# A change to a kernel

A Trainium2 kernel in raw Bass. Each change is traced through the code before it is run; then its result is given, and at the end why.

## The inputs

From the reference program:

~~~python
kernel_name = 'mk_vit_tower_d1_tok_img1024_r4_2910c6'
~~~

The reference program's inputs, by name, type and shape:

~~~text
x: float32 [32, 512, 256, 4]
L0_tok_weight: float32 [256, 4]
L0_tok_weighted_sum: float32 [256, 256]
L0_attn_Wq: float32 [256, 256]
L0_attn_bq: float32 [256]
L0_attn_Wk: float32 [256, 256]
L0_attn_bk: float32 [256]
L0_attn_Wv: float32 [256, 256]
L0_attn_bv: float32 [256]
L0_attn_Wo: float32 [256, 256]
L0_attn_bo: float32 [256]
L0_attn_Wpk: float32 [256, 256]
L0_attn_bpk: float32 [256]
L0_attn_Wpq: float32 [256, 256]
L0_attn_bpq: float32 [256]
L0_attn_rel_emb: float32 [128, 256]
L0_attn_ln_g: float32 [256]
L0_attn_ln_b: float32 [256]
L0_ffn_router_w: float32 [256, 8]
L0_ffn_router_b: float32 [8]
L0_ffn_w1: float32 [8, 256, 1024]
L0_ffn_b1: float32 [8, 1024]
L0_ffn_w2: float32 [8, 1024, 256]
L0_ffn_b2: float32 [8, 256]
~~~

## The kernel

This version passes the check below. Parts that the changes do not touch are left out, as marked.

~~~python
from contextlib import ExitStack
import numpy as np
import concourse.bass as bass
from concourse import mybir
F32 = mybir.dt.float32
BF16 = mybir.dt.bfloat16
I32 = mybir.dt.int32
U32 = mybir.dt.uint32
ALU = mybir.AluOpType
ACT = mybir.ActivationFunctionType
AX = mybir.AxisListType
P = 128
S = 512
H = 256
ND = 4
NH = 16
HD = H // NH
QT = S // P
# ... lines 19 to 23 left out
TOPK = 512
FC = DFF // P
CT = TOPK // P
# ... lines 27 to 29 left out
TW = 2 * TLOW
PITCH = 4 * P
NEAR = 3 * P
AHEAD = 4
SLOTS = 6
SIDE_A = (0, 0, 1, 0, 2, 1)
SIDE_B = (0, 1, 0, 2, 0, 1)
ST = SLOTS * HD
PLAIN = 3
# ... lines 39 to 43 left out
SH = 2
SR = 4
GH = 4
NG = NH // GH
# ... lines 48 to 50 left out
XG = H + NE
BITS = 30
def after(eng, sem, count):
    if not isinstance(count, int) or count > 0:
        eng.wait_ge(sem, count)
# ... lines 56 to 107 left out
def project(nc, io, B, ctx, sem, passed, d_tab, d_plain, d_stack, d_kterm, d_v, d_h):
# ... lines 109 to 123 left out
    with ExitStack() as tctx:
# ... lines 125 to 139 left out
        rest = tsb("rest", [P, 2, HC, TW])
# ... lines 141 to 169 left out
        with nc.Block() as block:
# ... lines 171 to 191 left out
            def _(dve):
# ... lines 193 to 209 left out
                step(nc.vector.tensor_tensor(rel[:], rel[:], lnb[:], ALU.add))
# ... lines 211 to 214 left out
                step(nc.vector.tensor_tensor(pos[:], t_pos[:], bp[:], ALU.add))
# ... lines 216 to 219 left out
                step(nc.vector.tensor_tensor(rest[:], tab, parts[:, :, :, 0], ALU.subtract))
                step(nc.vector.tensor_copy(parts[:, :, :, 1], rest[:]))
                step(nc.vector.tensor_tensor(rest[:], rest[:], parts[:, :, :, 1], ALU.subtract))
                step(nc.vector.tensor_copy(parts[:, :, :, 2], rest[:]))
                for side in range(2):
                    step(nc.vector.tensor_tensor(qk_bias[:, 2 + side], qk_bias[:, 1],
                                                 consts[:, 0, :, side], ALU.add))
# ... lines 227 to 289 left out
    (h_done, h_kept, st_done, mo_done, ve_done, rs_done, xn_done, turn_done, turnA, turnD,
     qk_done, qk_kept, t_done, t_kept, low_done, mid_done, parts_done, v_done, v_kept,
     v_const) = (sem("p_" + n) for n in (
         "h_done", "h_kept", "st_done", "mo_done", "ve_done", "rs_done", "xn_done", "turn_done",
         "turnA", "turnD", "qk_done", "qk_kept", "t_done", "t_kept", "low_done", "mid_done",
# ... lines 295 to 301 left out
    with nc.Block() as block:
# ... lines 303 to 331 left out
        def _(pe):
# ... lines 333 to 342 left out
            def turn(n):
                after(pe, xn_done, n + 1)
                after(pe, turnA, n)
                after(pe, turnD, n)
                for c in range(HC):
                    for t in range(QT):
                        mm = pe.transpose(m_turn[:, c, t * P:(t + 1) * P], xn[:, t, c * P:(c + 1) * P], ident[:])
                    mm.then_inc(turn_done, 1)
            def project_qk(n, m):
                if m == 0:
                    after(pe, turnA, n + 1)
                    after(pe, turnD, n + 1)
# ... lines 355 to 366 left out
            def project_v(n):
                for half in range(2):
                    after(pe, v_kept, 2 * n + half)
                    for t in range(2):
                        at = (2 * half + t) * P
                        for c in range(HC):
                            mm = pe.matmul(m_v[:, t], xnT[:, c, at:at + P], wv[:, c], start=(c == 0),
# ... lines 374 to 394 left out
        def _(act):
            def keep_h(n, i, u, half):
                if half == 0 and not (isinstance(n, int) and n < 2):
                    after(act, h_out[u], 16 * i)
                    after(act, xn_done, n - 1)
                after(act, h_done, 2 * n + half + 1)
                nc.scalar.activation(h_sb[:, u, 2 * half:2 * half + 2], m_h[:, 2 * half:2 * half + 2],
                                     ACT.Identity).then_inc(h_kept, 1)
            def keep_turned(n):
                after(act, turn_done, HC * n + 1)
                nc.scalar.activation(xnT[:, 0], m_turn[:, 0], ACT.Identity).then_inc(turnA, 1)
            def keep_qk(n, i, u, m):
# ... lines 407 to 414 left out
                if m < HC:
                    nc.scalar.activation(full_q[:, c], src, ACT.Identity, bias=qk_bias[:, 0, c:c + 1])
                    ins = nc.scalar.activation(part_q[:, u, 0, c], src, ACT.Identity,
                                               bias=qk_bias[:, 0, c:c + 1])
                else:
                    for out in (full_k[:, c], part_k[:, u, 0, c]):
                        nc.scalar.activation(out[:, 0:S], src, ACT.Identity, bias=qk_bias[:, 2, c:c + 1])
                        ins = nc.scalar.activation(out[:, S:], src[:, 0:KW - S], ACT.Identity,
                                                   bias=qk_bias[:, 3, c:c + 1])
                ins.then_inc(qk_kept, 1)
            def keep_terms(n):
# ... lines 426 to 428 left out
                nc.scalar.activation(full_t[:], m_t[:], ACT.Identity, bias=kterm_bias[:])
                nc.scalar.activation(part_t[:, 0], m_t[:], ACT.Identity, bias=kterm_bias[:]).then_inc(t_kept, 1)
# ... lines 431 to 448 left out
        def _(pool):
# ... lines 450 to 453 left out
            def lower(n, u, m):
# ... lines 455 to 457 left out
                left, full, part = ((rest_q[:, c], full_q[:, c], part_q[:, u, 0, c]) if m < HC else
                                    (rest_k[:, c], full_k[:, c], part_k[:, u, 0, c]))
                nc.gpsimd.tensor_tensor(left, full, part, ALU.subtract).then_inc(low_done, 1)
# ... lines 461 to 473 left out
        def _(dve):
            def moments_of(n, u, half):
                for t in (2 * half, 2 * half + 1):
                    after(dve, h_kept, 2 * n + half + 1)
# ... lines 478 to 484 left out
            def norm(n, u):
                after(dve, rs_done, n + 1)
                after(dve, turn_done, HC * n)
                for t in range(QT):
                    ins = nc.vector.tensor_scalar(xn[:, t], h_sb[:, u, t], moments[:, t, 0:1], rstd[:, t:t + 1],
                                                  ALU.subtract, ALU.mult)
                ins.then_inc(xn_done, 1)
            def keep_turned(n):
                after(dve, turn_done, HC * n + 2)
                nc.vector.tensor_copy(xnT[:, 1], m_turn[:, 1]).then_inc(turnD, 1)
            def keep_v(n, half):
                after(dve, v_done, 2 * n + half + 1)
                if half == 0:
                    after(dve, v_out, 16 * n)
                nc.vector.tensor_tensor(
                    v_sb[:, 2 * half:2 * half + 2, :, 0:HD],
                    m_v[:].rearrange("p t (h d) -> p t h d", d=HD),
                    bv_row[:].rearrange("p (h d) -> p h d", d=HD).unsqueeze(1).to_broadcast([P, 2, NH, HD]),
                    ALU.add).then_inc(v_kept, 1)
            def split(n, u, m):
                c = m % HC
                after(dve, low_done, (CH + 1) * n + m + 1)
                if m < HC:
                    a, mid, low = rest_q[:, c], part_q[:, u, 1, c], part_q[:, u, 2, c]
                elif m < CH:
                    a, mid, low = rest_k[:, c], part_k[:, u, 1, c], part_k[:, u, 2, c]
                else:
                    a, mid, low = full_t[:], part_t[:, 1], part_t[:, 2]
                nc.vector.tensor_copy(mid, a).then_inc(mid_done, 1)
                after(dve, mid_done, (CH + 1) * n + m + 1)
                nc.vector.tensor_tensor(low, a, mid, ALU.subtract).then_inc(parts_done, 1)
            def batch(n, u, more):
                keep_turned(n)
                split(n, u, 0)
                split(n, u, 1)
                if more:
                    moments_of(n + 1, 1 - u, 0)
                split(n, u, 2)
                if more:
                    moments_of(n + 1, 1 - u, 1)
                    spread_of(n + 1)
                keep_v(n, 0)
                if more:
                    norm(n + 1, 1 - u)
                keep_v(n, 1)
                split(n, u, 3)
                split(n, u, CH)
            dve.wait_ge(v_const, 1)
            moments_of(0, 0, 0)
            moments_of(0, 0, 1)
            spread_of(0)
            norm(0, 0)
            def body(i, last):
                batch(2 * i, 0, True)
                batch(2 * i + 1, 1, not last)
            peeled(dve, pairs, body)
def attend(nc, io, B, ctx, sem, passed, d_tab, d_plain, d_stack, d_kterm, d_v, d_skew, d_ctx):
    def sb(name, shape, dt=F32):
        return ctx.enter_context(nc.sbuf_tensor("a_" + name, shape, dt))
    def ps(name, shape):
        return ctx.enter_context(nc.psum_tensor("a_ps_" + name, shape, F32))
    ident = sb("ident", [P, P])
    past = sb("past", [P, 2, P])
    tabs = sb("tabs", [ST + 3 + PLAIN, 2, NH, TW], BF16)
    stack = sb("stack", [ST + 3 + PLAIN, SR, SH, SW], BF16)
    skew_in = sb("skew_in", [P, 2, 2, QT, TW])
    bias = sb("bias", [P, AHEAD, 2, QT, S])
    beyond = sb("beyond", [P, 2, 2, QT - 1, P])
    scored = sb("scored", [P, 2, QT, S])
    top_of = sb("top_of", [P, 2, QT])
    shift = sb("shift", [P, 2, QT])
    probs = sb("probs", [P, 2, QT, S])
    probsT = sb("probsT", [P, QT, S])
    values = sb("values", [P, 2, QT, NH // 2, VROW])
    ctx_sb = sb("ctx_sb", [P, 2, S])
    m_tab = ps("m_tab", [P, 2, 2, TW])
    m_s = ps("m_s", [P, 2, S])
    m_t = ps("m_t", [P, 2, S])
    m_ctx = ps("m_ctx", [P, S])
    const_in, zeroed, zeroed_p, zero_out = (sem("a_" + n) for n in ("const_in", "zeroed", "zeroed_p", "zero_out"))
    stack_in = [sem(f"a_stack_in{u}") for u in range(SR)]
# ... lines 566 to 574 stand in the diff
    READS = 6
    TURN = 2
    scratch = d_skew.tensor
    plane = P * PITCH
# ... lines 579 to 584 stand in the diff
            sp.dma_start(ident[:], io["ident"]).then_inc(const_in, 16)
            sp.dma_start(past[:], io["past"]).then_inc(const_in, 16)
            for w in range(2):
                for j in range(SLOTS):
                    part = (SIDE_B if w == 0 else SIDE_A)[j]
                    sp.dma_start(tabs[j * HD:(j + 1) * HD, w],
                                 d_tab[w, part].rearrange("(h d) x -> d h x", d=HD)).then_inc(const_in, 16)
            sp.wait_ge(zeroed_p, 2)
            sp.dma_start(tabs[ST + 3:, 1], d_plain).then_inc(const_in, 16)
            def load_stack(b, g):
                u = g % SR
                for j in range(SLOTS):
                    sp.dma_start(stack[j * HD:(j + 1) * HD, u],
                                 d_stack[b, j, g * SH * HD:(g + 1) * SH * HD].rearrange("(h d) x -> d h x", d=HD)
                                 ).then_inc(stack_in[u], 16)
                sp.dma_start(stack[ST:ST + 3, u, :, S:], d_kterm[b, :, g * SH:(g + 1) * SH]
                             ).then_inc(stack_in[u], 16)
            def load_values(b, half):
                sp.dma_start(values[:, half],
                             d_v[b].rearrange("(t p) x -> p t x", p=P)[
                                 :, :, half * NH // 2 * VROW:(half + 1) * NH // 2 * VROW]
                             .rearrange("p t (h r) -> p t h r", r=VROW)).then_inc(values_in[half], 16)
            def write_tables(n, hh):
                u, slot = hh % 2, hh % RING
                for kept in (tab_c, tab_p):
                    settled(sp, kept, 2 * (n + 1), passed)
                sp.dma_start(d_skew[slot].rearrange("w t p x -> p (w t) x")[:, :, FIRST:FIRST + TW],
                             skew_in[:, u].rearrange("p w t x -> p (w t) x")).then_inc(skew_out[u], 16)
            def read_tables(n, b, hh):
                u, v, slot = hh % 2, hh % AHEAD, hh % RING
                settled(sp, skew_out[u], 16 * (NH // 2 * b + hh // 2 + 1), passed)
                settled(sp, s_kept, QT * (n - AHEAD + 1), passed)
                for w in range(2):
# ... lines 618 to 625 stand in the diff
                        sp.dma_start(bass.AP(tile.tensor, tile.offset + p0 * row + at + x0,
                                             [[row, p1 - p0], [to, 2], [1, x1 - x0]]),
                                     bass.AP(scratch, base + skip + p0 * (PITCH - 1) + x0,
                                             [[PITCH - 1, p1 - p0], [step, 2], [1, x1 - x0]])
                                     ).then_inc(bias_in[v], 16)
            def store_ctx(b, g):
                settled(sp, ctx_kept, NG * b + g + 1, passed)
                to = d_ctx[b, g] if g >= 0 else d_ctx[b - 1, NG - 1]
                sp.dma_start(to, ctx_sb[:, g % 2]).then_inc(ctx_out, 16)
            sp.wait_ge(zeroed_p, 4)
            load_stack(0, 0)
            sp.wait_ge(zeroed, 1)
            for slot in range(RING):
                rows = d_skew[slot].rearrange("w t p x -> p (w t) x")
                for a in (0, FIRST + TW):
                    sp.dma_start(rows[:, :, a:a + P], scored[:, 0, 0:2].rearrange("p a (t x) -> p (a t) x", x=P)
                                 ).then_inc(zero_out, 16)
            for g in range(1, SR - 1):
# ... lines 644 to 651 stand in the diff
                if m >= LEAD - NEXT:
                    read_tables(m - LEAD + NEXT, 0, m - LEAD + NEXT)
            def body(b, last):
                for hh in range(NH):
                    n = NH * b + hh
                    if not (last and hh + NEXT >= NH):
                        m = hh + NEXT
                        read_tables(n + NEXT, b + m // NH, m % NH)
                    if hh % SH == 0:
                        g = hh // SH + SR - 1
                        if not (last and g >= NS):
                            settled(sp, s_done, QT * n, passed)
                            load_stack(b + g // NS, g % NS)
                    if not (last and hh + LEAD >= NH):
                        write_tables(n + LEAD, (hh + LEAD) % NH)
                    if hh == TURN and not early(b, hh, NH):
                        settled(sp, pv_done, n - TURN, passed)
                        load_values(b, 1)
                    if hh == NH // 2 + TURN and not last:
                        settled(sp, pv_done, n - TURN, passed)
                        load_values(b + 1, 0)
                    if hh % GH == TURN and not early(b, hh, GH):
                        store_ctx(b, hh // GH - 1)
            peeled(sp, B, body)
            store_ctx(B - 1, NG - 1)
            sp.wait_ge(ctx_out, 16 * NG * B)
# ... lines 678 to 684 stand in the diff
                u = hh % 2
                after(pool, filled, 2 * (n - 1))
                for w, kept in ((0, tab_c), (1, tab_p)):
                    after(pool, kept, 2 * (n + 1))
                    high = skew_in[:, u, w, 1:QT, 0:1] if w == 0 else skew_in[:, u, w, 0:QT - 1, TW - 1:TW]
                    nc.gpsimd.tensor_tensor(beyond[:, u, w], past[:, w].unsqueeze(1).to_broadcast([P, QT - 1, P]),
                                            high.to_broadcast([P, QT - 1, P]), ALU.mult).then_inc(beyond_done, 1)
            def fill(n, b, hh):
                u, v = hh % 2, hh % AHEAD
                after(pool, bias_in[v], 16 * READS * (NH // AHEAD * b + hh // AHEAD + 1))
                after(pool, beyond_done, 2 * (n + 1))
                for w in range(2):
                    tile = bias[:, v, w, 0]
                    block_of = bass.AP(tile.tensor, tile.offset + (S if w == 0 else P),
                                       [list(tile.ap[0]), [S + P, QT - 1], [1, P]])
                    nc.gpsimd.tensor_tensor(block_of, block_of, beyond[:, u, w], ALU.add).then_inc(filled, 1)
            for m in range(LEAD):
                if m >= LEAD - NEXT:
                    fill(m - LEAD + NEXT, 0, m - LEAD + NEXT)
                constants(m, m)
            def body(b, last):
                for hh in range(NH):
                    n = NH * b + hh
                    if not (last and hh + NEXT >= NH):
                        fill(n + NEXT, b + (hh + NEXT) // NH, (hh + NEXT) % NH)
                    if not (last and hh + LEAD >= NH):
                        constants(n + LEAD, (hh + LEAD) % NH)
            peeled(pool, B, body)
        @block.tensor
        def _(pe):
            def tables(n, b, hh, part):
                g, w, half = hh // SH, part % 2, part // 2
                if hh % SH == 0 and part == 0:
                    after(pe, stack_in[g % SR], 16 * STACKS * (NS // SR * b + g // SR + 1))
                after(pe, (tab_c, tab_p)[w], 2 * n + half)
                for k in range(2):
                    at = (S if w else 0) + (2 * half + k) * P
                    rows = ST + 3 + PLAIN if w else ST
                    mm = pe.matmul(m_tab[:, w, k], stack[0:rows, g % SR, hh % SH, at:at + P], tabs[0:rows, w, hh],
                                   start=True, stop=True)
                mm.then_inc(tab_done, 1)
# ... lines 726 to 731 stand in the diff
                q = row[:, t * P:(t + 1) * P]
                far = max(0, t - 1) * P
                if far:
                    pe.matmul(bank[:, 0:far], q, row[:, 2 * S:2 * S + far], start=True, stop=False,
                              skip_group_check=True)
                pe.matmul(bank[:, far:], q, row[:, S + far:2 * S], start=not far, stop=False,
                          skip_group_check=True)
                near = [k for k in range(QT) if abs(k - t) <= 1]
                for k in near:
                    mm = pe.matmul(bank[:, k * P:(k + 1) * P], bias[:, hh % AHEAD, 1, k, t * P:(t + 1) * P],
                                   ident[:], start=False, stop=(k == near[-1]), is_transpose=True,
                                   skip_group_check=True)
                mm.then_inc(s_done, 1)
            def turn(n, hh, k):
                if k == 0:
                    after(pe, exp_done, QT * (n + 1))
                after(pe, (turnA, turnD)[k % 2], 2 * n + k // 2)
                for t in range(QT):
                    mm = pe.transpose(m_t[:, k % 2, t * P:(t + 1) * P], probs[:, hh % 2, t, k * P:(k + 1) * P],
                                      ident[:])
                mm.then_inc(turn_done, 1)
            def context(n, b, hh, k):
                half, j = hh // (NH // 2), hh % GH
                if k == 0 and hh % (NH // 2) == 0:
                    after(pe, values_in[half], 16 * (b + 1))
                if k == 0 and j == 0:
                    after(pe, ctx_kept, NG * b + hh // GH)
                after(pe, (turnA, turnD)[k % 2], 2 * n + k // 2 + 1)
                mm = pe.matmul(m_ctx[j * CROW:j * CROW + VROW], values[:, half, k, hh % (NH // 2)],
                               probsT[:, k], start=(k == 0), stop=(k == QT - 1))
                if k == QT - 1:
                    mm.then_inc(pv_done, 1)
            def turned(n, b, hh):
                for k in range(QT):
                    turn(n, hh, k)
                    if k:
                        context(n, b, hh, k - 1)
                context(n, b, hh, QT - 1)
            pe.wait_ge(const_in, 16 * (3 + 2 * SLOTS))
            pe.wait_ge(zeroed_p, 4)
            for m in range(LEAD):
                for part in range(4):
                    tables(m, 0, m, part)
            def body(b, last):
                for hh in range(NH):
                    n, m = NH * b + hh, hh + LEAD
                    old = not early(b, hh, TURN)
                    behind = (n - TURN, b - 1 if hh < TURN else b, (hh - TURN) % NH)
                    for t in range(QT):
                        scores(n, hh, t)
                        if t == 0 and not early(b, hh, TURN + 1):
                            at = hh - TURN - 1
                            context(n - TURN - 1, b - 1 if at < 0 else b, at % NH, QT - 1)
                        if old:
                            turn(behind[0], behind[2], t)
                        if t < 2 and not (last and m >= NH):
                            for part in (2 * t, 2 * t + 1):
                                tables(n + LEAD, b + m // NH, m % NH, part)
                        if old and t:
                            context(*behind, t - 1)
            peeled(pe, B, body)
            context(HEADS - TURN - 1, B - 1, NH - TURN - 1, QT - 1)
            for lag in range(TURN, 0, -1):
                turned(HEADS - lag, B - 1, NH - lag)
        @block.scalar
        def _(act):
            def keep_tables(n, hh, half):
                u = hh % 2
                after(act, tab_done, 4 * n + 2 * half + 1)
                if half == 0:
                    wait_tables(act, skew_out, n, hh)
# ... lines 803 to 808 stand in the diff
                    after(act, shifted, n + 1)
                    after(act, turn_done, QT * (n - 1))
                nc.scalar.activation(probs[:, u, t], scored[:, u, t], ACT.Exp, bias=shift[:, u, t:t + 1],
                                     scale=SCALE).then_inc(exp_done, 1)
            def keep_turned(n, k):
                after(act, turn_done, QT * n + k + 1)
                after(act, pv_done, n)
                nc.scalar.activation(probsT[:, k], m_t[:, 0], ACT.Identity).then_inc(turnA, 1)
            def keep_context(n, b, hh):
                g = hh // GH
                after(act, pv_done, n + 1)
                after(act, ctx_out, 16 * (NG * b + g))
                nc.scalar.activation(ctx_sb[:, g % 2], m_ctx[:], ACT.Identity).then_inc(ctx_kept, 1)
# ... lines 822 to 832 stand in the diff
                            at = hh - TURN - 1
                            keep_context(n - TURN - 1, b - 1 if at < 0 else b, at % NH)
                        if old and t % 2 == 0:
                            keep_turned(n - TURN, t)
                        if t < 2 and not (last and m >= NH):
                            keep_tables(n + LEAD, m % NH, t)
            peeled(act, B, body)
            for t in range(QT):
                exponent(HEADS - 1, NH - 1, t)
            for lag in range(TURN, 0, -1):
                keep_turned(HEADS - lag, 0)
                keep_turned(HEADS - lag, 2)
            keep_context(HEADS - 1, B - 1, NH - 1)
        @block.vector
        def _(dve):
            nc.vector.memset(tabs[ST:, 1], 0.0).then_inc(zeroed_p, 1)
            nc.vector.memset(m_ctx[:], 0.0).then_inc(zeroed_p, 1)
# ... lines 850 to 855 stand in the diff
                if half == 0:
# ... lines 857 to 866 stand in the diff
                                               -3.0e38, ALU.add, ALU.max, top_of[:, u, t:t + 1]
                                               ).then_inc(s_kept, 1)
            def shift_of(n, hh):
                u = hh % 2
                after(dve, s_kept, QT * (n + 1))
                nc.vector.tensor_scalar(shift[:, u], top_of[:, u], -SCALE, None, ALU.mult).then_inc(shifted, 1)
            def keep_turned(n, k):
                after(dve, turn_done, QT * n + k + 1)
                after(dve, pv_done, n)
                nc.vector.tensor_copy(probsT[:, k], m_t[:, 1]).then_inc(turnD, 1)
# ... lines 877 to 887 stand in the diff
                            keep_turned(n - TURN, t)
                        if t < 2 and not (last and m >= NH):
                            keep_tables(n + LEAD, m % NH, t)
            peeled(dve, B, body)
            for lag in range(TURN, 0, -1):
                keep_turned(HEADS - lag, 1)
                keep_turned(HEADS - lag, 3)
def wait_tables(eng, skew_out, n, hh):
    if not (isinstance(n, int) and n < 2):
        eng.wait_ge(skew_out[hh % 2], 8 * (n - hh % 2))
def output(nc, io, B, ctx, sem, passed, scores, d_h, d_ctx, d_share, d_xg):
    def sb(name, shape, dt=F32):
        return ctx.enter_context(nc.sbuf_tensor("o_" + name, shape, dt))
    def ps(name, shape):
        return ctx.enter_context(nc.psum_tensor("o_ps_" + name, shape, F32))
    ident, wo = sb("ident", [P, P]), sb("wo", [P, HC, H])
    bo_row, wr, br_row = sb("bo_row", [P, H]), sb("wr", [P, HC, NE]), sb("br_row", [P, NE])
    minus_half = sb("minus_half", [P, QT])
    h_in, h_new = sb("h_in", [P, 2, QT, H]), sb("h_new", [P, 2, QT, H])
    c_in, shares = sb("c_in", [P, 2, HC, S]), sb("shares", [P, 2, HC, S])
    ctxn = sb("ctxn", [P, 2, HC, S])
    stats, moments = sb("stats", [P, QT, 6]), sb("moments", [P, QT, 2])
    var_eps, rstd = sb("var_eps", [P, QT]), sb("rstd", [P, QT])
    xg, xT = sb("xg", [P, 2, QT, XG]), sb("xT", [P, HC, S])
    logits, expd = sb("logits", [P, QT, NE]), sb("expd", [P, QT, NE])
    top_of, total, share = sb("top_of", [P, QT]), sb("total", [P, QT]), sb("share", [P, QT])
    m_o, m_turn, m_r = ps("m_o", [P, 2, QT, H]), ps("m_turn", [P, HC, S]), ps("m_r", [P, QT, NE])
    rows = min(P, B * NH)
    each = B * NH // rows
    assert rows >= 2 * NH
    sums = sb("sums", [rows, each, S])
    const_in, half_set = sem("o_const_in"), sem("o_half_set")
    sums_in, inverted = sem("o_sums_in"), sem("o_inverted")
    sums_out = [sem(f"o_sums_out{u}") for u in range(2)]
    batch_in = [sem(f"o_batch_in{u}") for u in range(2)]
    h_stored = [sem(f"o_h_stored{u}") for u in range(2)]
    xg_stored = [sem(f"o_xg_stored{u}") for u in range(2)]
    (scaled, o_done, h_added, h_done, st_done, mo_done, ve_done, rs_done, xn_done, turn_done,
     turned, r_done, soft, exp_done, xg_done) = (sem("o_" + n) for n in (
         "scaled", "o_done", "h_added", "h_done", "st_done", "mo_done", "ve_done", "rs_done",
         "xn_done", "turn_done", "turned", "r_done", "soft", "exp_done", "xg_done"))
    consts = [(ident[:], io["ident"]), (wo[:], io["Wo"].rearrange("(c p) o -> p c o", p=P)),
              (bo_row[:], io["bo"].partition_broadcast(P)),
              (wr[:], io["router_w"].rearrange("(c p) o -> p c o", p=P)),
              (br_row[:], io["router_b"].partition_broadcast(P))]
    LOADS = 1 + 2 * HC
    SOFT = 6
    pairs = B // 2
    with nc.Block() as block:
        @block.sync
        def _(sp):
            first = d_ctx[0, 0, HD]
            for e in range(each):
                sp.dma_start(sums[:, e], bass.AP(first.tensor, first.offset + e * rows * CROW * S,
                                                 [[CROW * S, rows], [1, S]])).then_inc(sums_in, 16)
            for dst, src in consts:
                sp.dma_start(dst, src).then_inc(const_in, 16)
            def load_inputs(n, u):
                sp.dma_start(h_in[:, u], d_h[n].rearrange("(t p) o -> p t o", p=P)).then_inc(batch_in[u], 16)
                for c in range(HC):
                    at = d_ctx[n, c * (NG // HC)]
                    sp.dma_start(c_in[:, u, c], bass.AP(at.tensor, at.offset,
                                                        [[CROW * S, NH // HC], [S, HD], [1, S]])
                                 ).then_inc(batch_in[u], 16)
            def load_shares(n, u):
                for c in range(HC):
                    of = d_share[n, c * (NH // HC)]
                    sp.dma_start(shares[:, u, c], bass.AP(of.tensor, of.offset, [[S, NH // HC], [0, HD], [1, S]])
                                 ).then_inc(batch_in[u], 16)
            for u in range(2):
                load_inputs(u, u)
            for e in range(each):
                sp.wait_ge(inverted, e + 1)
                sp.dma_start(d_share.rearrange("b h s -> (b h) s")[e * rows:(e + 1) * rows], sums[:, e]
                             ).then_inc(sums_out[min(e, 1)], 16)
                if e == 0:
                    sp.wait_ge(sums_out[0], 16)
                    for u in range(2):
                        load_shares(u, u)
            if each > 1:
# ... lines 968 to 989 left out
        def _(pool):
# ... lines 991 to 997 left out
            def add_bias(n, u):
                nc.gpsimd.tensor_tensor(h_in[:, u], h_in[:, u], bo_row[:].unsqueeze(1).to_broadcast([P, QT, H]),
                                        ALU.add).then_inc(h_added, 1)
# ... lines 1001 to 1018 left out
        def _(pe):
# ... lines 1020 to 1027 left out
            def turn(n, u):
                after(pe, xn_done, n + 1)
                after(pe, turned, HC * n)
                for c in range(HC):
# ... lines 1032 to 1034 left out
                    mm.then_inc(turn_done, 1)
# ... lines 1036 to 1055 left out
        def _(act):
            def body(i, last):
                for u in range(2):
                    n = 2 * i + u
                    for c in range(HC):
                        after(act, turn_done, HC * n + c + 1)
                        after(act, r_done, n)
                        nc.scalar.activation(xT[:, c], m_turn[:, c], ACT.Identity).then_inc(turned, 1)
                    after(act, soft, SOFT * n + 3)
                    nc.scalar.activation(expd[:], logits[:], ACT.Exp).then_inc(exp_done, 1)
            peeled(act, pairs, body)
        @block.vector
        def _(dve):
# ... lines 1069 to 1072 left out
            def moments_of(n, i, u):
# ... lines 1074 to 1076 left out
                nc.vector.tensor_tensor(h_new[:, u], m_o[:, u], h_in[:, u], ALU.add).then_inc(h_done, 1)
# ... lines 1078 to 1092 left out
            def soft_scores(n, u):
# ... lines 1094 to 1097 left out
                step(nc.vector.tensor_tensor(logits[:], m_r[:], br_row[:].unsqueeze(1).to_broadcast([P, QT, NE]),
                                             ALU.add), 1)
# ... lines 1100 to 1102 left out
                after(dve, exp_done, n + 1)
                step(nc.vector.tensor_reduce(total[:], expd[:], AX.X, ALU.add), 4)
# ... lines 1105 to 1107 left out
                step(nc.vector.tensor_tensor(scores[:, :, bass.ts(n, QT)].rearrange("p e t -> p t e"), expd[:],
# ... lines 1109 to 1119 left out
def choose(nc, io, NT, ctx, sem, passed, scores, chosen, d_scores, d_floor, load_expert):
# ... lines 1121 to 1125 left out
    before = sb("before", [P, P], BF16)
# ... lines 1127 to 1160 left out
    with nc.Block() as block:
# ... lines 1162 to 1200 left out
        def _(dve):
# ... lines 1202 to 1217 left out
            with dve.Fori(0, BITS, 1) as r:
# ... lines 1219 to 1222 left out
                chain(nc.vector.tensor_scalar(marks[:], spread[:], trial[:].bitcast(F32), 0.0, ALU.is_ge, ALU.add,
# ... lines 1224 to 1229 left out
            step(nc.vector.tensor_scalar(marks[:], spread[:], pair[:, 0:1], 0.0, ALU.is_gt, ALU.add,
                                         accum_out=held[:]))
            dve.wait_ge(c_pe, BITS + 1)
            step(nc.vector.tensor_scalar(pair[:, 1:2], m_count[:], -1.0, float(TOPK), ALU.mult, ALU.add))
# ... lines 1234 to 1239 left out
            def ranks():
# ... lines 1241 to 1244 left out
                step(nc.vector.tensor_tensor_scan(flat(rank), flat(restart), flat(run), 0.0, ALU.mult, ALU.add))
                step(nc.vector.tensor_tensor(flat(rank), flat(rank), flat(run), ALU.subtract))
                step(nc.vector.tensor_tensor(flat(rank), flat(rank), below, ALU.add))
# ... lines 1248 to 1251 left out
            step(nc.vector.tensor_tensor(mask[:], sel[:], above[:], ALU.add))
            dve.wait_ge(c_pe, BITS + 3)
            ranks()
            step(nc.vector.tensor_tensor(sel[:], sel[:], above[:], ALU.add))
            step(nc.vector.scalar_tensor_tensor(rank[:], rank[:], 1.0, sel[:], ALU.add, ALU.mult))
# ... lines 1257 to 1278 left out
            step(nc.vector.scalar_tensor_tensor(index[:], m_list[:, :, 0], float(P), index[:], ALU.mult, ALU.add))
# ... lines 1280 to 1282 left out
def experts(nc, io, T, ctx, sem, passed, chosen, d_xg, w1, w2, b2, w_in, load_expert):
# ... lines 1284 to 1290 left out
    rows, rowsT = sb("rows", [P, 2, CT, XG]), sb("rowsT", [P, HC, TOPK])
# ... lines 1292 to 1296 left out
    (picked, gated, turn_done, turnA, turnD, one_done, one_kept, two_done, two_kept, ready, added) = (
        sem("e_" + n) for n in ("picked", "gated", "turn_done", "turnA", "turnD", "one_done", "one_kept",
# ... lines 1299 to 1301 left out
    with nc.Block() as block:
# ... lines 1303 to 1313 left out
        def _(pool):
            def gather(e, i, u):
                settled(pool, picked, e + 1, passed)
                for c in range(CT):
                    nc.gpsimd.indirect_dma_start(
                        out=rows[:, u, c], out_offset=None, in_=d_xg,
                        in_offset=bass.IndirectOffsetOnAxis(ap=index[:, u, c:c + 1], axis=0)
                    ).then_inc(rows_in[u], 16)
            def add_to_out(e, u):
                for c in range(CT):
                    settled(pool, ready, CT * e + c + 1, passed)
                    nc.gpsimd.indirect_dma_start(
                        out=out_rows, out_offset=bass.IndirectOffsetOnAxis(ap=index[:, u, c:c + 1], axis=0),
                        in_=result[:, u, c], in_offset=None, compute_op=ALU.add).then_inc(added, 16)
# ... lines 1328 to 1337 left out
        def _(pe):
            pe.wait_ge(const_in, 32)
            def turn(e, i, u):
                after(pe, rows_in[u], 16 * CT * (i + 1))
                after(pe, turnA, e)
                after(pe, turnD, e)
                for c in range(HC):
                    for t in range(CT):
                        mm = pe.transpose(m_turn[:, c, t * P:(t + 1) * P], rows[:, u, t, c * P:(c + 1) * P],
                                          ident[:])
                    mm.then_inc(turn_done, 1)
            turn(0, 0, 0)
            def body(i, last):
                for u in range(2):
                    e = 2 * i + u
                    after(pe, w_in[u], 16 * W * (i + 1))
                    after(pe, turnA, e + 1)
                    after(pe, turnD, e + 1)
# ... lines 1356 to 1372 left out
        def _(act):
            act.wait_ge(const_in, 32)
            def keep_turned(e):
                after(act, turn_done, HC * e + 1)
                nc.scalar.activation(rowsT[:, 0], m_turn[:, 0], ACT.Identity).then_inc(turnA, 1)
            keep_turned(0)
            def body(i, last):
                for u in range(2):
                    e = 2 * i + u
                    after(act, two_done, CT * e)
                    for f in range(FC):
                        after(act, one_done, FC * e + f + 1)
                        nc.scalar.activation(hidden[:, f], m_1[:, f % 2], ACT.Relu,
                                             bias=b1[:, e, f:f + 1]).then_inc(one_kept, 1)
# ... lines 1387 to 1392 left out
        def _(dve):
# ... lines 1394 to 1397 left out
            def keep_turned(e, u):
                after(dve, turn_done, HC * e + 2)
                nc.vector.tensor_copy(rowsT[:, 1], m_turn[:, 1]).then_inc(turnD, 1)
                nc.vector.tensor_copy(gate[:, u], rows[:, u, :, H + e]).then_inc(gated, 1)
            def body(i, last):
                for u in range(2):
# ... lines 1404 to 1408 left out
                    for t in range(CT):
                        after(dve, two_done, CT * e + t + 1)
                        nc.vector.tensor_tensor(result[:, u, t], m_2[:, t % 2, 0:H], b2[:, u], ALU.add
# ... lines 1412 to 1421 left out
def distances():
# ... lines 1423 to 1425 left out
    far = np.ceil(np.log(np.maximum(a, 1) / mid) / np.log((reach - 1) / mid) * (mid - 1) - 1e-6) + mid
    bucket = np.where(a <= mid, d, far * np.sign(d)).astype(np.int64)
    return np.clip(bucket + SPAN, 0, NP - 1)
def shape_constants(B):
    row = distances()
    low, high = row[0], row[-1]
    assert (row[:S - TLOW] == low).all() and (row[S - 2 + TLOW:] == high).all()
    pick = np.zeros((P, 2, TW), np.float32)
    for x in range(TW):
        d = x - TLOW
        for w, at in ((0, TW - 1 - x), (1, x)):
            pick[row[d + S - 1], w, at] += 1
            pick[low, w, at] -= 1
# ... lines 1439 to 1452 left out
def kernel(**inputs):
# ... lines 1454 to 1456 left out
    B = g["x"].shape[0]
# ... lines 1458 to 1474 left out
~~~

## The check

Each version is built for the chip and then run in the instruction-level simulator with its race detector on. The run must end, and the outputs must be finite and agree with the reference within bounds. A version can fail by a data race, a semaphore race, a deadlock, NaN or inf, wrong values, a read of memory that it has not written, or a refusal by the build. The simulator fills memory that was never written with NaN and refuses most reads of bytes that still belong to an earlier tile.

## Change 1, to the kernel above

~~~diff
--- before.py
+++ after.py
@@ -566,9 +566,11 @@
     values_in = [sem(f"a_values_in{u}") for u in range(2)]
     skew_out = [sem(f"a_skew_out{u}") for u in range(2)]
     bias_in = [sem(f"a_bias_in{u}") for u in range(AHEAD)]
-    (tab_done, tab_c, tab_p, beyond_done, filled, s_done, s_kept, shifted, exp_done, turn_done, turnA, turnD,
+    (tab_done, tab_c, tab_p, beyond_done, filled, quarter_c, quarter_p,
+     s_done, s_kept, shifted, exp_done, turn_done, turnA, turnD,
      pv_done, ctx_kept, ctx_out) = (sem("a_" + n) for n in (
-         "tab_done", "tab_c", "tab_p", "beyond_done", "filled", "s_done", "s_kept", "shifted", "exp_done",
+         "tab_done", "tab_c", "tab_p", "beyond_done", "filled", "quarter_c", "quarter_p",
+         "s_done", "s_kept", "shifted", "exp_done",
          "turn_done", "turnA", "turnD", "pv_done", "ctx_kept", "ctx_out"))
     STACKS = SLOTS + 1
     HEADS = B * NH
@@ -579,6 +581,14 @@
     FIRST = P
     def early(b, hh, lag):
         return isinstance(b, int) and b == 0 and hh < lag
+    def quarters(hh, w):
+        half = P // 2
+        tile = bias[:, hh % AHEAD, w, 1]
+        row = tile.ap[0][0]
+        rows, block_of, beside = (half, 0, half) if w == 0 else (0, 2 * P + half, 2 * P + half - 1)
+        at = tile.offset + rows * row
+        return (bass.AP(tile.tensor, at + block_of, [[row, half], [S + P, 2], [1, half]]),
+                bass.AP(tile.tensor, at + beside, [[row, half], [S + P, 2], [0, half]]))
     with nc.Block() as block:
         @block.sync
         def _(sp):
@@ -618,8 +628,7 @@
                     base = (slot * 2 + w) * QT * plane + P - 1 + w
                     tile = bias[:, v, w, 0]
                     row = tile.ap[0][0]
-                    short = ((0, P // 2, 0, NEAR - P // 2), (P // 2, P, 0, NEAR)) if w == 0 else (
-                        (0, P // 2, 0, NEAR), (P // 2, P, P // 2, NEAR))
+                    short = (0, P // 2, 0, NEAR - P // 2), (P // 2, P, P // 2, NEAR)
                     for at, to, skip, step, (p0, p1, x0, x1) in (
                             (0, (QT - 1) * S + (QT - 2) * P, P, (QT - 1) * plane - P, (0, P, 0, 2 * P)),
                             *((S, S + P, plane, plane, part) for part in short)):
@@ -644,8 +653,8 @@
                 load_stack(0, g)
             load_values(0, 0)
             load_values(0, 1)
-            sp.wait_ge(zeroed, 6)
-            sp.wait_ge(zeroed_p, 5)
+            sp.wait_ge(zeroed, 7)
+            sp.wait_ge(zeroed_p, 6)
             sp.wait_ge(zero_out, 16 * 2 * RING)
             for m in range(LEAD):
                 write_tables(m, m)
@@ -678,7 +687,8 @@
         @block.gpsimd
         def _(pool):
             nc.gpsimd.memset(scored[:, 0, 0:2], 0.0).then_inc(zeroed, 1)
-            for t, x0, x1 in ((0, 2 * P, S), (1, 2 * P + P // 2, S), (2, 0, P), (2, S - P // 2, S), (3, 0, 2 * P)):
+            for t, x0, x1 in ((0, 2 * P, S), (1, 0, P // 2), (1, 2 * P + P // 2, S), (2, 0, P + P // 2),
+                              (2, S - P // 2, S), (3, 0, 2 * P)):
                 nc.gpsimd.memset(bias[:, :, 0, t, x0:x1], 0.0).then_inc(zeroed, 1)
             pool.wait_ge(const_in, 16 * (3 + 2 * SLOTS))
             def constants(n, hh):
@@ -726,6 +736,7 @@
             def scores(n, hh, t):
                 if t == 0:
                     after(pe, filled, 2 * (n + 1))
+                    after(pe, quarter_p, n + 1)
                 after(pe, s_kept, QT * n + t - 1)
                 bank = m_s[:, t % 2]
                 row = stack[0:ST + 3, hh // SH % SR, hh % SH]
@@ -803,6 +814,10 @@
                     after(act, beyond_done, 2 * (n - 1))
                 nc.scalar.activation(skew_in[:, u, 0, 2 * half:2 * half + 2], m_tab[:, 0], ACT.Identity
                                      ).then_inc(tab_c, 1)
+            def fill_quarter(n, hh):
+                after(act, filled, 2 * (n + 1))
+                out, constant = quarters(hh, 0)
+                nc.scalar.activation(out, constant, ACT.Identity).then_inc(quarter_c, 1)
             def exponent(n, hh, t):
                 u = hh % 2
                 if t == 0:
@@ -822,11 +837,14 @@
             for m in range(LEAD):
                 for half in range(2):
                     keep_tables(m, m, half)
+            fill_quarter(0, 0)
             def body(b, last):
                 for hh in range(NH):
                     n, m = NH * b + hh, hh + LEAD
                     old = not early(b, hh, TURN)
                     for t in range(QT):
+                        if t == 2 and not (last and hh == NH - 1):
+                            fill_quarter(n + 1, (hh + 1) % NH)
                         if not early(b, hh, 1):
                             exponent(n - 1, (hh - 1) % NH, t)
                         if t == 0 and hh % GH == TURN and not early(b, hh, GH):
@@ -850,6 +868,7 @@
             nc.vector.memset(stack[ST:, 0, :, 0:2 * S], 1.0).then_inc(zeroed_p, 1)
             nc.vector.memset(stack[ST:, 1:, :, 0:2 * S], 1.0).then_inc(zeroed_p, 1)
             nc.vector.memset(bias[:, :, 1, 1:3, 0:P + P // 2], 0.0).then_inc(zeroed_p, 1)
+            nc.vector.memset(bias[:, :, 1, 1:3, 2 * P + P // 2:S], 0.0).then_inc(zeroed_p, 1)
             def keep_tables(n, hh, half):
                 u = hh % 2
                 after(dve, tab_done, 4 * n + 2 * half + 2)
@@ -857,10 +876,14 @@
                     wait_tables(dve, skew_out, n, hh)
                     after(dve, beyond_done, 2 * (n - 1))
                 nc.vector.tensor_copy(skew_in[:, u, 1, 2 * half:2 * half + 2], m_tab[:, 1]).then_inc(tab_p, 1)
+            def fill_quarter(n, hh):
+                after(dve, filled, 2 * (n + 1))
+                out, constant = quarters(hh, 1)
+                nc.vector.tensor_copy(out, constant).then_inc(quarter_p, 1)
             def add_bias(n, hh, t):
                 u = hh % 2
                 if t == 0:
-                    after(dve, filled, 2 * (n + 1))
+                    after(dve, quarter_c, n + 1)
                     after(dve, exp_done, QT * (n - 1))
                 settled(dve, s_done, QT * n + t + 1, passed)
                 nc.vector.tensor_tensor_reduce(scored[:, u, t], m_s[:, t % 2], bias[:, hh % AHEAD, 0, t], 1.0,
@@ -877,11 +900,14 @@
             for m in range(LEAD):
                 for half in range(2):
                     keep_tables(m, m, half)
+            fill_quarter(0, 0)
             def body(b, last):
                 for hh in range(NH):
                     n, m = NH * b + hh, hh + LEAD
                     for t in range(QT):
                         add_bias(n, hh, t)
+                        if t == 1 and not (last and hh == NH - 1):
+                            fill_quarter(n + 1, (hh + 1) % NH)
                         if t == QT - 1:
                             shift_of(n, hh)
                         if t % 2 and not early(b, hh, TURN):
~~~

### Trace

1. Hunks in order.
 - Semaphores `quarter_c` and `quarter_p` are added.
 - Helper `quarters(hh, w)` builds two hand-made APs on `bias`.
 - `short` now has one form for both w.
 - The sync waits become `zeroed` 7 and `zeroed_p` 6.
 - The Pool memsets on `bias[:, :, 0]` become six: (1, 0, 64) is new and (2, 0, 128) widens to (2, 0, 192).
 - `scores` waits on `quarter_p`.
 - ACT gets `fill_quarter` (w=0), called for head 0 and then at t == 2.
 - DVE gets a memset of `bias[:, :, 1, 1:3, 320:512]` and `fill_quarter` (w=1), called for head 0 and then at t == 1.
 - `add_bias` waits on `quarter_c` instead of `filled`.

2. Geometry. The zero strips at `(0, FIRST + TW)`, each P wide, fill the 512-wide pitch if TW = 256. The source base is `P - 1 + w` with row step `PITCH - 1`, so partition p, column x reads pitch column 127+w-p+x. The table lies in columns 128..383. For w=0 everything with x ≤ p is left padding. For w=1 everything with x ≥ 256+p is right padding.

3. What is no longer loaded?
 - w=0, `at` = S: partitions 64..127 now load x 64..383. Dropped: t=1 cols 0..63 and t=2 cols 128..191.
 - w=1: partitions 0..63 load x 0..319. Dropped: t=1 cols 320..383 and t=2 cols 448..511.
 - `quarters` w=0: row 64, offset 0 from t=1, step S+P=640 reaches t=2 col 128. This matches.
 - `quarters` w=1: row 0, offset 320, then t=2 col 448. This matches too.
 The t=0 and t=3 blocks come from the unchanged (0, P, 0, 2P) read.

4. Is the neighbour column really the constant? For w=0 it is col 64 on partitions 64..127, at pitch column 191-p = 64..127, all padding below 128. For w=1 it is x=319 on p 0..63, at 447-p = 384..447, all padding. Both columns lie inside `block_of` of `fill` (w=0: t=1 cols 0..127; w=1: t=1 cols 256..383), so `beyond` was added there. Is `past` 1 at the corner x=p=64? Its construction is left out. Still, in `shape_constants` w=0 index 0 is d=127, and `row[S - 2 + TLOW:] == high` covers d ≥ 127, so every left padding cell must already carry that value in a kernel with right results. For w=1 the index 255 is also d=127. The constants agree over the whole quarter.

5. `fill` is an in-place add over the full block, so it reads the unloaded quarter. Is that NaN on the first trip? w=0: the memsets cover t=1 0..63 and t=2 0..191. w=1: the new memset covers cols 320..511 of t=1 and t=2. All AHEAD slots are covered. On later trips the quarter holds the old constant plus the new one, finite, and `fill_quarter` then overwrites it. No sum survives.

6. Coverage of the other reads. DVE reads all 512 columns for w=0. At t=1, cols 64..319 are loaded on both halves and 0..63 and 320..511 were memset. At t=2, 192..447 are loaded on both and 0..191 and 448..511 were memset. PE reads w=1, k=1 cols 0..383 and k=2 cols 128..511: p ≥ 64 misses 0..63 and 128..191, which the older memset 0:192 covers. Nothing unwritten is left.

7. Memset order and counts. Pool gives 1+6 = 7 increments of `zeroed` and DVE gives 6 of `zeroed_p`. The sync engine waits for both before any `read_tables`. `fill` waits on `bias_in`, so it also follows the memsets. The earlier waits `zeroed` 1 and `zeroed_p` 2 and 4 concern memsets that keep their place. READS stays 2*(1+2) = 6.

8. `add_bias` lost its `filled` wait. Can it read before the Pool add? It waits for `quarter_c` n+1, incremented by an activation behind `after(act, filled, 2 * (n + 1))`, so the add is behind it transitively. PE keeps `filled` and adds `quarter_p` n+1 for w=1.

9. Slot reuse: head 4 uses slot 0 again. Its DMA waits `s_kept` QT*1. That follows `add_bias(0)`, which follows `quarter_c` 1 (ACT write and its read of col 64). It also follows `s_done`, which follows PE's wait for `quarter_p` 1. Pool `fill(4)` then waits `bias_in[0]`. So the unreloaded quarter is ordered against both the old writers and the PE reader. Middle head n=16: (hh+1)%16 = 0, slot 0, and 16%4 = 0 agrees with the load.

10. Counts. The prologue does head 0. In body hh=0 of b=0, head 1. The last batch skips hh=15, so heads 0..HEADS-1 are each filled once, and `quarter_c` n+1 is always head n. Only one engine increments each semaphore, so no foreign increment can meet the wait.

11. Deadlock? DVE in head n after `add_bias(n, ·, 1)` waits for `filled` 2(n+2), that is `fill(n+1)`. NEXT and LEAD are left out; take the tightest NEXT = 1. Pool does `fill(n+1)` first in iteration n, after `constants(n-1+LEAD)`, which needs tables ACT and DVE kept in iteration n-1. The load `read_tables(n+1)` is first in sync iteration n and needs `s_kept` QT*(n-2), long passed. Besides its own `read_tables`, the sync items of iteration n-1 need only `tab_*`, `s_done` QT*(n-1), and old `pv_done` and `ctx_kept`. A larger NEXT moves `read_tables(n+1)` and `fill(n+1)` to an earlier iteration. ACT at t == 2 has the same dependency. DVE `add_bias(n, 0)` needs ACT's t == 2 of head n-1, preceded by table copies fed by PE at t = 0, 1 of that head; PE needs `s_kept` only through its first rows. PE's `scores(n, 0)` needs DVE's t == 1 of n-1, which is behind nothing of head n.

12. Prologue: both engines call `fill_quarter(0, 0)` after all LEAD copies. `fill(0)` needs `bias_in[0]` and `beyond_done` 2. Sync reaches `read_tables(0)` after writes fed by those copies. PE's table loop does not wait for the quarters, so this closes.

13. Operand legality. Both copies are SBUF to SBUF, fp32, partition start 64 or 0 with 64 partitions, and the later dims [640, 2] and [1 or 0, 64] stay within the partition's tensor row (t=2's last column at most). The Trainium skill's "SBUF — State Buffer" page requires dim 0 to step exactly one row, and `[row, half]` does. Source columns 64 and 319 are outside the destination, so the two-port copy hazard of overlapping operands does not arise. The memset AP has four dims. No SBUF grows, and two semaphores are added.

14. Weighing. No fault found. The riskiest access is Pool's in-place add on the quarter that is no longer reloaded; `settled(sp, s_kept, QT * (n - AHEAD + 1), passed)` with `after(dve, quarter_c, n + 1)` closes it. The residue is the hidden values of NEXT, LEAD and `past`. The forecast is a pass.

Verdict before the run: it passes the check (chance of passing: 88 in 100).

### Result

The version passed the check.

## Why change 1 passed

A near version failed with a data race:

~~~text
RaceCondition: Serialization hazard (Pool instruction with Q7 core 4 reading SBUF partitions 64-79 then Pool instruction with Q7 core 0 reading SBUF partitions 64-79): the earlier instruction is Pool instruction #210 and engine Pool is only synchronized with Pool instructions through #208 when the current instruction issues; two Q7 cores both reading, or both writing, the same 16 SBUF partitions at the same time can corrupt data and hang the Pool engine (seen on trn2 hardware). Make the Pool engine wait for the earlier instruction's completion before it issues the current one.
Earlier instruction:
[cut]
~~~

From that version to this one (the hunks that bear on the fault; 9 others are left out):

~~~diff
--- before.py
+++ after.py
@@ -581,4 +582,12 @@
     def early(b, hh, lag):
         return isinstance(b, int) and b == 0 and hh < lag
+    def quarters(hh, w):
+        half = P // 2
+        tile = bias[:, hh % AHEAD, w, 1]
+        row = tile.ap[0][0]
+        rows, block_of, beside = (half, 0, half) if w == 0 else (0, 2 * P + half, 2 * P + half - 1)
+        at = tile.offset + rows * row
+        return (bass.AP(tile.tensor, at + block_of, [[row, half], [S + P, 2], [1, half]]),
+                bass.AP(tile.tensor, at + beside, [[row, half], [S + P, 2], [0, half]]))
     with nc.Block() as block:
         @block.sync
@@ -694,16 +704,9 @@
                 after(pool, bias_in[v], 16 * READS * (NH // AHEAD * b + hh // AHEAD + 1))
                 after(pool, beyond_done, 2 * (n + 1))
-                half = P // 2
                 for w in range(2):
                     tile = bias[:, v, w, 0]
-                    row, first = tile.ap[0][0], tile.offset + (S if w == 0 else P)
-                    def part(p0, p1, x0):
-                        return (bass.AP(tile.tensor, first + p0 * row + x0, [[row, p1 - p0], [S + P, QT - 1], [1, half]]),
-                                beyond[p0:p1, u, w, :, x0:x0 + half])
-                    far = (half, P, 0) if w == 0 else (0, half, half)
-                    nc.gpsimd.tensor_copy(*part(*far)).then_inc(filled, 1)
-                    for rest in ((0, P, half - far[2]), (half - far[0], 3 * half - far[1], far[2])):
-                        block_of, constant = part(*rest)
-                        nc.gpsimd.tensor_tensor(block_of, block_of, constant, ALU.add).then_inc(filled, 1)
+                    block_of = bass.AP(tile.tensor, tile.offset + (S if w == 0 else P),
+                                       [list(tile.ap[0]), [S + P, QT - 1], [1, P]])
+                    nc.gpsimd.tensor_tensor(block_of, block_of, beyond[:, u, w], ALU.add).then_inc(filled, 1)
             for m in range(LEAD):
                 if m >= LEAD - NEXT:
@@ -811,4 +815,8 @@
                 nc.scalar.activation(skew_in[:, u, 0, 2 * half:2 * half + 2], m_tab[:, 0], ACT.Identity
                                      ).then_inc(tab_c, 1)
+            def fill_quarter(n, hh):
+                after(act, filled, 2 * (n + 1))
+                out, constant = quarters(hh, 0)
+                nc.scalar.activation(out, constant, ACT.Identity).then_inc(quarter_c, 1)
             def exponent(n, hh, t):
                 u = hh % 2
@@ -865,8 +877,12 @@
                     after(dve, beyond_done, 2 * (n - 1))
                 nc.vector.tensor_copy(skew_in[:, u, 1, 2 * half:2 * half + 2], m_tab[:, 1]).then_inc(tab_p, 1)
+            def fill_quarter(n, hh):
+                after(dve, filled, 2 * (n + 1))
+                out, constant = quarters(hh, 1)
+                nc.vector.tensor_copy(out, constant).then_inc(quarter_p, 1)
             def add_bias(n, hh, t):
                 u = hh % 2
                 if t == 0:
-                    after(dve, filled, FILLS * (n + 1))
+                    after(dve, quarter_c, n + 1)
                     after(dve, exp_done, QT * (n - 1))
                 settled(dve, s_done, QT * n + t + 1, passed)
~~~

It holds because every printed Pool compute instruction starts at partition 0, so each Q7 core keeps its own 16 partitions. The place most easily broken is `fill`, where a quarter block covers half of the partitions. The line that keeps it right is `nc.gpsimd.tensor_tensor(block_of, block_of, beyond[:, u, w], ALU.add)`, over all 128 partitions. The copies that start at partition 64 (w=0) or cover only partitions 0..63 (w=1) run on ACT and DVE through `fill_quarter`.

The near version cut `fill` into `part(p0, p1, x0)` pieces on Pool. For w=0, `far` starts at partition 64. For w=1, the last `rest` is (64, 128, 64), directly after (0, 128, 0), with no wait between. In a start-0 instruction core 4 reads partitions 64-79; in a start-64 instruction core 0 reads them. That is the pair of cores in the message. Which two calls are #210 and its successor is not printed. The w=1 adds fit badly. `fill` has no wait among its six calls, so Pool could not be synchronized through #208, two before #210, that late in a `fill`. The w=0 `far` copy (core 0 on partitions 64-79), followed at once by a (0, 128) add (core 4), would also clash earlier, in the opposite order of cores. A likelier pair is the last `constants` multiply, which starts at partition 0 and which the `beyond_done` wait need not cover, and then the w=0 `far` copy, which starts at 64.

The deciding rule comes from the message: two Q7 cores must not both read, or both write, the same 16 partitions at once. The GPSIMD page supports its basis: consecutive Pool instructions are no barrier between cores.

The trace in hindsight. The forecast was right. Steps 5, 6, 8 and 9 decided it: initial contents, coverage, the transitive `filled` wait and slot reuse. The Pool core hazard was never examined: step 13 checks the start-64 operand only as an ACT operand and does not ask why it is kept off Pool, so the near version's risk stayed unaddressed. Steps 2 and 4 rested on left-out values, TW = 256 and the content of `past`; step 11 rested on the left-out NEXT and LEAD. The pass settles, for the tested run, the doubts about deadlock and about the neighbour column holding the right constant. Chip behaviour: not run.

To carry over. When a Pool operation is split by partition range, check the start partition of neighbouring Pool instructions and how far they run: where both read, or both write, a start of 64 beside a start of 0 that runs past partition 63 makes different Q7 cores touch the same 16 partitions unless Pool waits for completion between them.
